# Rescheduling in a fused graph layer: the violation flag and first-row table in the sort's head phase, the bucket-base matmul, and a second layer norm split in two within each main step

A Trainium2 kernel in raw Bass, reviewed for correctness before it was run.

## The reference

~~~python
import numpy as np
import jax
import jax.numpy as jnp
def _softmax(x, axis=-1):
    return jax.nn.softmax(x, axis=axis)
def _gelu(x):
    return jax.nn.gelu(x, approximate=True)
def _silu(x):
    return jax.nn.silu(x)
def _sigmoid(x):
    return jax.nn.sigmoid(x)
def _layernorm(x, axis=-1, eps=1e-05):
    m = jnp.mean(x, axis=axis, keepdims=True)
    v = jnp.var(x, axis=axis, keepdims=True)
    return (x - m) / jnp.sqrt(v + eps)
def _scatter_add(tgt, idx, src, axis=0):
    return tgt.at[idx].add(src)
def _segment_sum(src, seg, n):
    return jax.ops.segment_sum(src, seg, n)
kernel_name = 'mk_gps_d1_gnn_r8_ea4e23'
def setup_inputs(seed: int=0):
    np.random.seed(seed)
    _w = jnp.asarray
    def _rec_inputs():
        import jax
        import jax.numpy as jnp
        _gk = jax.random.key(seed)
        x = -0.0002117 + 1 * jax.random.normal(jax.random.fold_in(_gk, 1), (12500, 256), jnp.float32)
        _s = jax.random.randint(jax.random.fold_in(_gk, 2), (100000,), 0, 12500, jnp.int32)
        _d = jax.random.randint(jax.random.fold_in(_gk, 3), (100000,), 0, 12500, jnp.int32)
        _loop = jnp.arange(12500, dtype=jnp.int32)
        src = jnp.concatenate([_s, _d, _loop])
        dst = jnp.concatenate([_d, _s, _loop])
        _o = jnp.argsort(dst, stable=True)
        src = src[_o]
        dst = dst[_o]
        edge_weight = jax.random.uniform(jax.random.fold_in(_gk, 12), (212500,), jnp.float32, 0.0, 1)
        return (x, src, dst, edge_weight)
    x, src, dst, edge_weight = _rec_inputs()
    def _L0_gnn_setup():
        import jax, jax.numpy as jnp
        import numpy as np
        N_NODES = 12500
        N_EDGES = 400000
        D_IN = 256
        D_OUT = 256
        key = jax.random.key(seed)
        k1, k2, k3, k4, k5 = jax.random.split(key, 5)
        x = jax.random.normal(k1, (N_NODES, D_IN), dtype=jnp.float32)
        weight = jax.random.normal(k2, (D_IN, D_OUT), dtype=jnp.float32) * (1.0 / np.sqrt(D_IN))
        adj_val = jax.random.uniform(k3, (N_EDGES,), dtype=jnp.float32)
        edge_row = jax.random.randint(k4, (N_EDGES,), 0, N_NODES, dtype=jnp.int32)
        edge_col = jax.random.randint(k5, (N_EDGES,), 0, N_NODES, dtype=jnp.int32)
        return {'x': x, 'weight': weight, 'adj_val': adj_val, 'edge_row': edge_row, 'edge_col': edge_col}
    _L0_gnn_all = _L0_gnn_setup()
    _L0_gnn_in = {k: v for k, v in _L0_gnn_all.items() if k in ('weight',)}
    del _L0_gnn_all
    def _L0_mix_setup():
        import jax, jax.numpy as jnp
        import numpy as np
        N, F, C, H = (32, 512, 256, 8)
        D = C // H
        EPS_ATTN = 1e-06
        EPS_LN = 1e-05
        def layer_norm(x, g, b):
            mu = jnp.mean(x, axis=-1, keepdims=True)
            var = jnp.var(x, axis=-1, keepdims=True)
            return (x - mu) * jax.lax.rsqrt(var + EPS_LN) * g + b
        key = jax.random.key(seed)
        ks = jax.random.split(key, 8)
        s = 1.0 / np.sqrt(C)
        return {'x': jax.random.normal(ks[0], (N, F, C), jnp.float32), 'Wqkv': jax.random.uniform(ks[1], (3 * C, C), jnp.float32, -s, s), 'ln1_g': jnp.ones((C,), jnp.float32), 'ln1_b': jnp.zeros((C,), jnp.float32), 'W1': jax.random.uniform(ks[2], (C, C), jnp.float32, -s, s), 'b1': jax.random.uniform(ks[3], (C,), jnp.float32, -s, s), 'W2': jax.random.uniform(ks[4], (C, C), jnp.float32, -s, s), 'b2': jax.random.uniform(ks[5], (C,), jnp.float32, -s, s), 'ln2_g': jnp.ones((C,), jnp.float32), 'ln2_b': jnp.zeros((C,), jnp.float32)}
    _L0_mix_all = _L0_mix_setup()
    _L0_mix_in = {k: v for k, v in _L0_mix_all.items() if k in ('Wqkv', 'ln1_g', 'ln1_b', 'W1', 'b1', 'W2', 'b2', 'ln2_g', 'ln2_b')}
    del _L0_mix_all
    def _L0_ffn_setup():
        import jax, jax.numpy as jnp
        import numpy as np
        B, S, D = (8, 512, 256)
        H = 4 * D
        CAPACITY = 0.5
        key = jax.random.key(seed)
        ks = jax.random.split(key, 6)
        x = jax.random.normal(ks[0], (B, S, D), dtype=jnp.float32)
        attention_mask = jnp.zeros((B, 1, 1, S), dtype=jnp.float32)
        wr = jax.random.normal(ks[1], (D, 1), dtype=jnp.float32) * 0.02
        br = jnp.zeros((1,), dtype=jnp.float32)
        w1 = jax.random.normal(ks[2], (D, H), dtype=jnp.float32) * 0.02
        b1 = jnp.zeros((H,), dtype=jnp.float32)
        w2 = jax.random.normal(ks[3], (H, D), dtype=jnp.float32) * 0.02
        b2 = jnp.zeros((D,), dtype=jnp.float32)
        return {'x': x, 'attention_mask': attention_mask, 'wr': wr, 'br': br, 'w1': w1, 'b1': b1, 'w2': w2, 'b2': b2}
    _L0_ffn_all = _L0_ffn_setup()
    _L0_ffn_in = {k: v for k, v in _L0_ffn_all.items() if k in ('attention_mask', 'wr', 'br', 'w1', 'b1', 'w2', 'b2')}
    del _L0_ffn_all
    return {'x': x, 'src': src, 'dst': dst, 'edge_weight': edge_weight, 'L0_gnn_weight': _L0_gnn_in['weight'], 'L0_mix_Wqkv': _L0_mix_in['Wqkv'], 'L0_mix_ln1_g': _L0_mix_in['ln1_g'], 'L0_mix_ln1_b': _L0_mix_in['ln1_b'], 'L0_mix_W1': _L0_mix_in['W1'], 'L0_mix_b1': _L0_mix_in['b1'], 'L0_mix_W2': _L0_mix_in['W2'], 'L0_mix_b2': _L0_mix_in['b2'], 'L0_mix_ln2_g': _L0_mix_in['ln2_g'], 'L0_mix_ln2_b': _L0_mix_in['ln2_b'], 'L0_ffn_attention_mask': _L0_ffn_in['attention_mask'], 'L0_ffn_wr': _L0_ffn_in['wr'], 'L0_ffn_br': _L0_ffn_in['br'], 'L0_ffn_w1': _L0_ffn_in['w1'], 'L0_ffn_b1': _L0_ffn_in['b1'], 'L0_ffn_w2': _L0_ffn_in['w2'], 'L0_ffn_b2': _L0_ffn_in['b2']}
def reference(x, src, dst, edge_weight, L0_gnn_weight, L0_mix_Wqkv, L0_mix_ln1_g, L0_mix_ln1_b, L0_mix_W1, L0_mix_b1, L0_mix_W2, L0_mix_b2, L0_mix_ln2_g, L0_mix_ln2_b, L0_ffn_attention_mask, L0_ffn_wr, L0_ffn_br, L0_ffn_w1, L0_ffn_b1, L0_ffn_w2, L0_ffn_b2):
    import jax
    import jax.numpy as jnp
    def _L0_gnn_ref(x, weight, adj_val, edge_row, edge_col):
        import jax, jax.numpy as jnp
        import numpy as np
        N_NODES = 12500
        N_EDGES = 400000
        D_IN = 256
        D_OUT = 256
        support = jnp.matmul(x, weight)
        msgs = adj_val[:, None] * support[edge_col]
        out = jax.ops.segment_sum(msgs, edge_row, num_segments=x.shape[0])
        return out
    def _L0_mix_ref(x, Wqkv, ln1_g, ln1_b, W1, b1, W2, b2, ln2_g, ln2_b):
        import jax, jax.numpy as jnp
        import numpy as np
        N, F, C, H = (32, 512, 256, 8)
        D = C // H
        EPS_ATTN = 1e-06
        EPS_LN = 1e-05
        def layer_norm(x, g, b):
            mu = jnp.mean(x, axis=-1, keepdims=True)
            var = jnp.var(x, axis=-1, keepdims=True)
            return (x - mu) * jax.lax.rsqrt(var + EPS_LN) * g + b
        n, f, c = x.shape
        qkv = jnp.einsum('nfc,oc->nfo', x, Wqkv)
        q, k, v = jnp.split(qkv, 3, axis=-1)
        q = q.reshape(n, f, H, D)
        k = k.reshape(n, f, H, D)
        v = v.reshape(n, f, H, D)
        q = jax.nn.elu(q) + 1.0
        k = jax.nn.elu(k) + 1.0
        kv = jnp.einsum('nshd,nshm->nhmd', k, v)
        ksum = jnp.sum(k, axis=1)
        z = 1.0 / (jnp.einsum('nlhd,nhd->nlh', q, ksum) + EPS_ATTN)
        t = jnp.einsum('nlhd,nhmd,nlh->nlhm', q, kv, z)
        t = t.reshape(n, f, c)
        x1 = layer_norm(t + x, ln1_g, ln1_b)
        h = jax.nn.gelu(jnp.einsum('nfc,oc->nfo', x1, W1) + b1, approximate=False)
        y = jnp.einsum('nfc,oc->nfo', h, W2) + b2
        return layer_norm(y + x1, ln2_g, ln2_b)
    def _L0_ffn_ref(x, attention_mask, wr, br, w1, b1, w2, b2):
        import jax, jax.numpy as jnp
        import numpy as np
        B, S, D = (8, 512, 256)
        H = 4 * D
        CAPACITY = 0.5
        b, s, d = x.shape
        weights = (jnp.einsum('bsd,do->bso', x, wr) + br)[..., 0]
        k = max(1, int(CAPACITY * s))
        kk = k - 1 if k > 1 else 1
        _, idx = jax.lax.top_k(weights, k)
        sel_idx = idx[:, :kk]
        sel = jnp.take_along_axis(x, sel_idx[:, :, None], axis=1)
        h = jax.nn.gelu(jnp.einsum('bkd,dh->bkh', sel, w1) + b1)
        y = jnp.einsum('bkh,hd->bkd', h, w2) + b2
        w_sel = jnp.take_along_axis(weights, sel_idx, axis=1)
        y = y * w_sel[..., None]
        batch_idx = jnp.arange(b)[:, None]
        processed = jnp.zeros_like(x).at[batch_idx, sel_idx].set(y)
        return processed + x
    xn = _layernorm(x, axis=-1)
    x = x + _L0_gnn_ref(xn, L0_gnn_weight, edge_weight, src, dst) + _L0_mix_ref(xn[None], L0_mix_Wqkv, L0_mix_ln1_g, L0_mix_ln1_b, L0_mix_W1, L0_mix_b1, L0_mix_W2, L0_mix_b2, L0_mix_ln2_g, L0_mix_ln2_b)[0]
    x = x + _L0_ffn_ref(_layernorm(x, axis=-1)[None], L0_ffn_attention_mask, L0_ffn_wr, L0_ffn_br, L0_ffn_w1, L0_ffn_b1, L0_ffn_w2, L0_ffn_b2)[0]
    return x
_drawn_inputs = setup_inputs
def setup_inputs(seed=0):
    import zlib
    import numpy as np
    out = dict(_drawn_inputs(seed))
    spreads = {'L0_mix_ln1_g': (1.0, 0.2),
     'L0_mix_ln1_b': (0.0, 0.1),
     'L0_mix_ln2_g': (1.0, 0.2),
     'L0_mix_ln2_b': (0.0, 0.1),
     'L0_ffn_b1': (0.0, 0.8),
     'L0_ffn_b2': (0.0, 0.8)}
    factors = {'L0_mix_Wqkv': 8.0,
     'L0_mix_b1': 8.0,
     'L0_mix_b2': 4.975,
     'L0_ffn_wr': 7.492,
     'L0_ffn_w1': 7.657,
     'L0_ffn_w2': 7.162}
    for name, (base, spread) in spreads.items():
        noise = np.random.default_rng([zlib.crc32(name.encode()), seed]).standard_normal(out[name].shape)
        drawn = base * np.exp(spread * noise) if base else spread * noise
        out[name] = jnp.asarray(drawn.astype(out[name].dtype))
    for name, factor in factors.items():
        out[name] = (out[name] * factor).astype(out[name].dtype)
    return out
~~~

## The kernel before

This version passed the check below.

Parts that the change does not touch are left out, as marked.

~~~python
import concourse.bass as bass
from concourse import mybir
from contextlib import ExitStack
import numpy as np
N, C, E, HEADS, HID, NQKV = 12500, 256, 212500, 8, 1024, 768
P = 128
CC = C // P
NT = (N + P - 1) // P
LASTROWS = N - (NT - 1) * P
KEEP = max(1, int(0.5 * N)) - 1
FP = -(-KEEP // (2 * P))
EPS_LN, EPS_ATTN = 1e-5, 1e-6
T = 13
SBE = T * P
NSB = -(-E // SBE)
EPAD = NSB * SBE
ETAIL = E - (NSB - 1) * SBE
PC = 7
S = 2 * PC
NPR = PC * P
V = 6
QD = 4
NQ = NSB // QD
GS = 256
GP = GS // 2
RW = C + 2
RG = 8
NGMAX = (EPAD + NSB * NT + NT * (GS - 1)) // GS
NGROUPS = 1 + NGMAX + RG + 1
GJ = -(-NGROUPS // P)
DUMPP = NGROUPS * GP
LEAST = SBE // 2
NDUMP = NPR - LEAST
DUMPS = 4
KB, BT = 4, 4
G = 7
NG = NT // G
CLEARS = NT + RG - 1
MIDSB = NT // 2 + 2
FIRST0 = 16
def gps_layer_kernel(nc, x, src, dst, edge_weight, gnn_w, wqkv, ln1_g, ln1_b, w1, b1, w2, b2,
# ... lines 42 to 44 left out
    ALU, ACT, AX = mybir.AluOpType, mybir.ActivationFunctionType, mybir.AxisListType
    ds = bass.ds
    SIGN = -2147483648
    NEWTON = 3 + 3 * 3
    brow_d = nc.dram_tensor("bucket_rows", [NSB, SBE], F16).ap()
    drel_d = nc.dram_tensor("slot_rows_in_window", [NSB, S * P], BF16).ap()
    xn_d = nc.dram_tensor("xn_rows", [NT * P, C], F32).ap()
    xnT_d = nc.dram_tensor("xn_transposed", [NT, P, C], F32).ap()
    sup_d = nc.dram_tensor("support_rows", [(NT + 1) * P, 3 * C], BF16).ap()
    qT_d = nc.dram_tensor("q_transposed", [NT, P, C], F32).ap()
    wmix_d = nc.dram_tensor("mix_weights", [P, 2 * CC * C], F32).ap()
    rows_d = nc.dram_tensor("sorted_rows", [2 * (DUMPP + DUMPS * NDUMP), RW], F32).ap()
    pairs_d = rows_d.rearrange("(q k) f -> q (k f)", k=2)
    gb_d = nc.dram_tensor("group_bucket", [GJ * P], I32).ap()
    with ExitStack() as ctx:
        def sb(name, shape, dt=F32):
            return ctx.enter_context(nc.sbuf_tensor(name, shape, dt))
        def sem(name):
            return ctx.enter_context(nc.semaphore(name))
# ... lines 64 to 118 left out
        real = sb("real", [P, 1])
        def part(at, *shape, of=acc):
            n = int(np.prod(shape))
            ap = of[:, at:at + n]
# ... lines 123 to 143 left out
        GC = G * C
# ... lines 145 to 213 left out
        ps = ctx.enter_context(nc.psum_tensor("ps", [P, 8, 512], F32))
        HT, TRI, SLOT, TPX, SUPP = 0, 1, 2, 6, 7
        PRM, TP, MSG, KVA, QPS, KVPS = 0, 1, 2, 4, 5, 6
        POS = 256
        TPS, XTPS, HPS, YPS = 4, 7, 7, 6
        GRP = 4
# ... lines 220 to 281 left out
        TAB = 6 + 16
        NA = NT // 2
        FRONT, BACK = 0, 2
# ... lines 285 to 324 left out
        def _(sp):
# ... lines 326 to 368 left out
            def browb_load(j, k, first=False):
                if not first:
                    sp.wait_ge(ohT_ready, QD * (j - 1) + k + 1)
                sp.dma_start(browb[:, k, :], brow_d[ds(QD * j + k, 1), :].to_broadcast([P, SBE])).then_inc(
                    browb_in[k], 16)
            def stage_out(s, g, i, more):
                sp.wait_ge(xn_ready, G * (g + 1))
                sp.dma_start(lanes(tiles_of(xn_d)[ds(g * G, G)]), x_g[s]).then_inc(xn_out[s], 16)
# ... lines 377 to 382 left out
            def sup_out(s, g):
                sp.wait_ge(spl_done, SPL0 + G * (g + 1))
                sp.dma_start(lanes(tiles_of(sup_d[0:NT * P])[ds(g * G, G)]), sup_g[s]).then_inc(xg_out[s], 16)
            def head_step(i, more, first=False):
                for s in range(2):
                    for j in (2, 3):
# ... lines 389 to 405 left out
            for s in range(2):
                sp.wait_ge(xg_out[s], 32 * (1 + NG // 2))
                sp.wait_ge(xn_out[s], 16 * (NG // 2))
            sp.wait_ge(first_ready, 2)
            def window(i, k):
                first = sp.value_load(firstb[0:1, ds(i, 1)], min_val=0, max_val=N - 1)
# ... lines 412 to 425 left out
            def x_back(m, last=False):
                sp.dma_start(xb[:, 0, :], x[ds(2 * P * m, P), :]).then_inc(x_in, 16)
                if last:
                    sp.dma_start(xb[0:LASTROWS, 1, :], x[(NT - 1) * P:N, :]).then_inc(x_in, 16)
                else:
                    sp.dma_start(xb[:, 1, :], x[ds(2 * P * m + P, P), :]).then_inc(x_in, 16)
            def step(h, k, att=None, last_att=False, mix=None, front=False, mid=False, back=False):
                i = 2 * h + k
                static = isinstance(i, int)
# ... lines 435 to 441 left out
                if more:
                    sp.wait_ge(t_mm, mix + 1)
                    qT_load(mix + 1)
                if not static or i + 2 < NSB:
# ... lines 446 to 465 left out
                if more:
                    sp.wait_ge(xnb_read, mix + 1)
                    xnb_load(mix + 1)
                if mid:
                    sp.wait_ge(mix_done, MIX0 + 2 * (mix - 1))
                    x_back(mix - 1, isinstance(mix, int) and mix == NA)
            sp.wait_ge(tabs_done, 1)
            window(0, 0)
            for u in range(2):
                att_load(u, u)
            sp.wait_ge(flag_ready, 2)
            sp.sem_inc(cleared_first, FIRST0)
            early = sp.value_load(meta[0:1, 3:4], min_val=1, max_val=CLEARS)
# ... lines 479 to 495 left out
            for k in range(2):
                sp.wait_ge(scat[k], 16 * PC * (NSB // 2))
            steps = sp.value_load(meta[0:1, 1:2], min_val=1, max_val=NGMAX // RG + 1)
            with sp.Fori(0, steps) as i:
                for k in range(KB):
# ... lines 501 to 538 left out
        def _(pool):
# ... lines 540 to 550 left out
            g.memset(ones_b[:, :], 1.0).then_inc(iotas, 1)
            g.memset(onesf[:, :], 1.0).then_inc(iotas, 1)
            g.memset(maskc[:, :], 1.0).then_inc(iotas, 1)
            g.memset(kvb[:, :, :], 0.0).then_inc(iotas, 1)
# ... lines 555 to 578 left out
            pool.wait_ge(meta_ready, 1)
            pool.wait_ge(flag_ready, 2)
            pool.wait_ge(first_ready, 2)
            pool.wait_ge(clear_ok, 1)
            wide = pool.value_load(meta[0:1, 2:3], min_val=0, max_val=NSB)
            def step(h, k, att=None, last_att=False, mix=None, front=False, mid=False, back=False):
                i = 2 * h + k
                first = isinstance(i, int) and i == 0
                pool.wait_ge(pos_ready, i + 1)
                pool.wait_ge(meta_out, i + 1)
                pool.wait_ge(ds_out, i + 1)
                if isinstance(i, int) and i == MIDSB:
                    pool.wait_ge(clear_ok, 2)
                pool.sem_inc(passed, 1)
                with pool.If(wide > 0):
                    g.tensor_tensor(dsg[:, :], dslot[:, k, :], firstb[:, ds(i, 1)].to_broadcast([P, S]),
                                    ALU.add).then_inc(dsg_ready, 1)
                    pool.wait_ge(dsg_ready, i + 1)
# ... lines 597 to 604 left out
                        g.tensor_tensor(r, g3[:, 0:C], g3[:, C:2 * C], ALU.add).then_inc(gadd, 1)
                        pool.wait_ge(gadd, 2 * (S * i + s) + 1)
                        pool.sem_inc(passed, 1)
                        g.tensor_tensor(r, r, g3[:, 2 * C:3 * C], ALU.add).then_inc(gadd, 1)
                        pool.wait_ge(gadd, 2 * (S * i + s) + 2)
                        pool.sem_inc(passed, 1)
                for c in range(PC):
                    pool.wait_ge(row_ready, ROW0 + PC * i + c + 1)
                    pool.sem_inc(passed, 1)
                    g.indirect_dma_start(pairs_d, bass.IndirectOffsetOnAxis(posu[:, PC * k + c:PC * k + c + 1], 0),
                                         rowbuf[:, S * k + 2 * c:S * k + 2 * c + 2, :].rearrange("p a b -> p (a b)"),
                                         None).then_inc(scat[k], 16)
                    if c == 2 and not first:
                        pool.wait_ge(scat[1 - k], 16 * PC * (h + k))
                        pool.sem_inc(rows_left, 1)
                    if c == 3 and back:
                        pool.wait_ge(x_in, 32 * (mix - 1))
                        pool.sem_inc(passed, 1)
                        g.tensor_tensor(xb, xb, vec[:, LN2B:LN2B + 1, :].to_broadcast([P, 2, C]),
                                        ALU.add).then_inc(xb_ready, 1)
            step(0, 0)
            step(0, 1)
            with pool.Fori(1, NA // 2) as h:
                for k in range(2):
                    step(h, k)
            blocks_of_main(pool, step, attention=False)
            pool.sem_inc(acc_done, ACC0)
            pool.wait_ge(gb_in, 16)
            g.iota(bits[:, :, :], [[2, 16], [0, 6]], base=0, channel_multiplier=0).then_inc(bits_ready, 1)
            pool.wait_ge(mix_done, MIX0 + 2 * NA)
            steps = pool.value_load(meta[0:1, 1:2], min_val=1, max_val=NGMAX // RG + 1)
            with pool.Fori(0, steps) as i:
                for k in range(KB):
# ... lines 638 to 683 left out
        def _(pe):
# ... lines 685 to 698 left out
            pe.wait_ge(wraw_in, 112)
            for job, (rows, c) in enumerate((([0, 1, 2, 3], 0), ([4, 5], 0), ([0, 1, 2, 3], 1), ([4, 5], 1))):
                blocks(job, [wraw[:, r, c * P:(c + 1) * P] for r in rows])
            for job, at in ((4, 6), (5, 8)):
                blocks(job, [wraw[:, at + r, c * P:(c + 1) * P] for c in range(CC) for r in range(2)])
            for k, tab in enumerate((fbkt, floc, rew, fdrel)):
                if k == 2:
                    pe.wait_ge(ew_in, 48)
                else:
                    pe.wait_ge(raw_ready, (2, 4, 0, 6)[k])
                for q in range(4):
                    n = min(4, T - 4 * q)
                    blocks(6 + 4 * k + q, [tab[:, (4 * q + r) * P:(4 * q + r + 1) * P] for r in range(n)])
            pe.wait_ge(tab_read, TAB)
            pe.wait_ge(viol_ready, 1)
            mm(ps[0:1, TRI, 0:1], tk[:, 0:1], onesf[:, 0:1], start=True, stop=True).then_inc(viol_mm, 1)
            pe.wait_ge(flag_ready, 1)
            pe.wait_ge(first_ready, 1)
            mm(ps[:, TRI, 0:NSB], onesf[:, :], pball[:, :], start=True, stop=True).then_inc(first_mm, 1)
            pe.wait_ge(first_ready, 2)
            def slot_bounds(start, stop):
                for b in range(4):
                    for u in range(2):
                        last = mm(ps[:, SLOT + b, 208 * u:208 * u + 208], zeros_b[:, 0:P], zeros_b[:, :],
                                  start=start and u == 0, stop=stop and u == 1)
                return last
            def kv_bounds(start, stop):
                for u in range(2):
                    last = mm(ps[:, KVA, u * (P + 1):(u + 1) * (P + 1)], zeros_b[:, 0:P], zeros_b[:, 0:P + 1],
                              start=start and u == 0, stop=stop and u == 1)
                return last
            slot_bounds(True, False)
            def heads(j, par):
                pe.wait_ge(ohT_ready, QD * (j + 1))
                pe.wait_ge(scan_done, j)
# ... lines 734 to 736 left out
                last.then_inc(ht_mm, 1)
            def bases(j):
                pe.wait_ge(pairs_ready, j + 1)
                pe.wait_ge(bias_ready, j)
                mm(ps[:, TRI, 0:QD], tri, small[:, 2, :], start=True, stop=True).then_inc(tri_mm, 1)
            def slots(j, k):
                pe.wait_ge(prod_made, 2 * QD + QD * j + k + 1)
# ... lines 744 to 755 left out
            def support(i, s, t):
                n = 2 * G * i + G * s + t
                if t + 1 < G:
                    xn_transpose(i, s, t + 1)
                pe.wait_ge(xnT_ready, XNT0 + n + 1)
                pe.wait_ge(sup_ready, SUP0 + n)
                for c in range(CC):
                    last = mm(ps[:, SUPP, 0:C], xnT_g[s][:, t, c * P:(c + 1) * P], gw_s[:, c, :],
                              start=c == 0, stop=c == CC - 1)
                last.then_inc(sup_mm, 1)
            def quad(j, par, more=True, tile=lambda k: None):
                if more:
                    heads(j + 1, 1 - par)
                for k in range(QD):
                    slots(j, k)
                    tile(k)
                if more:
                    bases(j + 1)
            pe.wait_ge(w_in, 16 * 6)
            heads(0, 0)
            bases(0)
            with pe.Fori(0, NG // 2) as i:
                for s in range(2):
                    xn_transpose(i, s, 0)
                    quad(4 * i + 2 * s, 0, tile=lambda k: support(i, s, k))
                    quad(4 * i + 2 * s + 1, 1, tile=lambda k: support(i, s, QD + k) if QD + k < G else None)
            for j in range(2 * NG, NQ):
                quad(j, j % 2, more=j + 1 < NQ)
            slot_bounds(False, True).then_inc(slot_mm, 1)
            pe.wait_ge(g_ready, 2)
            mm(ps[:, HT, 0:NT], tabl[:, 0, :], tabl[:, 1, 0:NT], start=True, stop=True)
            mm(ps[:, HT, P:P + 1], tri, gcol[:, :], start=True, stop=True).then_inc(cs_mm, 1)
            pe.wait_ge(g_ready, 3)
            mm(ps[0:1, HT, P + 1:P + 2], tabl[:, 13, 0:1], onesf[:, 0:1], start=True, stop=True).then_inc(cs_mm, 1)
            pe.wait_ge(slotr_ready, 4)
            for q in range(4):
# ... lines 792 to 794 left out
            pe.wait_ge(d_ready, 1)
            mm(ps[:, TRI, 0:NSB], tabl[:, 2, :], tabl[:, 3, :], start=True, stop=True).then_inc(delta_mm, 1)
            pe.wait_ge(slots_done, 4)
            pe.wait_ge(del_ready, 1)
# ... lines 799 to 809 left out
            def positions(i):
                pe.wait_ge(g_made, i + 1)
                pe.sem_inc(passed, 1)
                q = ps[:, TP, POS:POS + 3 * PC]
                mm(q, ident_b[:, :], qtab[:, :, :].rearrange("p c v -> p (c v)"), start=True, stop=False)
                for c in range(PC):
                    last = mm(ps[:, TP, POS + 3 * c:POS + 3 * c + 3], gq[:, c * P:(c + 1) * P],
                              delt[:, ds(i, 1), :].rearrange("p a v -> p (a v)"), start=False, stop=c == PC - 1)
                last.then_inc(pos_mm, 1)
# ... lines 819 to 874 left out
            def mlp_down(m):
                pe.wait_ge(h_ready, H0 + 2 * (m + 1))
                pe.wait_ge(y_left, m + 1)
                for u in range(2):
# ... lines 879 to 881 left out
                    for c in range(CC):
                        mm(ps[:, YPS, u * C + c * P:u * C + (c + 1) * P], x1T[:, c, u * P:(u + 1) * P], diag_g1[:, c, :],
                           start=False, stop=False)
                    last = mm(ps[:, YPS, u * C:(u + 1) * C], onesf[0:1, :], vec[0:1, B2, :], start=False, stop=True)
                last.then_inc(y_mm, 1)
            def step(h, k, att=None, last_att=False, mix=None, front=False, mid=False, back=False):
                i = 2 * h + k
                static = isinstance(i, int)
# ... lines 890 to 893 left out
                if front:
                    if static and mix == 0:
                        pe.wait_ge(kvb_ready, 1)
                        pe.wait_ge(wmix_in, 16)
# ... lines 898 to 940 left out
            blocks_of_main(pe, step)
            pe.wait_ge(mix_done, MIX0 + 2 * NA)
            pe.wait_ge(row_ready, ROW0 + PC * NSB)
            steps = pe.value_load(meta[0:1, 1:2], min_val=1, max_val=NGMAX // RG + 1)
# ... lines 945 to 1007 left out
        def _(act):
            A = nc.scalar.activation
# ... lines 1010 to 1059 left out
            def ranks(j, par):
                act.wait_ge(bias_ready, j + 1)
                act.wait_ge(prod_made, QD * (j + 1))
                for k in range(QD):
                    A(rts[:, par, k, :], buf[:, k * P:(k + 1) * P], ACT.Identity,
                      bias=small[:, 3, k:k + 1]).then_inc(rts_ready, 1)
            def group(i, s, more=True):
                ranks(4 * i + 2 * s, 0)
                xnT_tile(i, s, 0)
# ... lines 1069 to 1102 left out
            def elu_parts(n, u):
# ... lines 1104 to 1111 left out
                A(vext[:, u, :, 0:P], ps[:, KVPS + u, C:2 * C].rearrange("p (c f) -> p c f", c=CC), ACT.Copy,
                  scale=maskc[:, ds(n, 1)]).then_inc(elu_a, 1)
            def step(h, k, att=None, last_att=False, mix=None, front=False, mid=False, back=False):
                i = 2 * h + k
                more = not isinstance(i, int) or i + 2 < NSB
# ... lines 1117 to 1126 left out
                if mid:
                    act.wait_ge(x1T_mm, mix)
                    A(x1T.rearrange("p c r -> p (c r)"), ps[:, XTPS, :], ACT.Copy).then_inc(x1T_ready, 1)
                evict(i, k, 1)
# ... lines 1131 to 1136 left out
                if mid:
                    act.wait_ge(h_mm, mix)
                    for m in range(CC):
                        A(hT[:, m, :], ps[:, HPS, m * C:(m + 1) * C], ACT.Gelu,
# ... lines 1141 to 1146 left out
                if front:
                    act.wait_ge(norm_ready, NORM0 + mix + 1)
                    for u in range(2):
                        A(x1[:, u, :], y2[:, u, :], ACT.Identity, scale=rs[:, FRONT + u:FRONT + u + 1],
                          bias=nb[:, FRONT + u:FRONT + u + 1]).then_inc(x1_ready, 1)
                if front and not mid:
                    A(spare[:, :], one[:, :], ACT.Gelu).then_inc(passed, 1)
            act.wait_ge(tabs_done, 1)
# ... lines 1155 to 1162 left out
            def hidden(i, s):
                for m in range(HID // P):
                    act.wait_ge(fh_mm, 8 * i + m + 1)
                    A(fhT[:, s, m, :], ps[:, 2 + m % 2, 0:C], ACT.Gelu_apprx_tanh,
                      bias=fb1_c[:, m:m + 1]).then_inc(fh_ready, 1)
            act.wait_ge(mix_done, MIX0 + 2 * NA)
            steps = act.value_load(meta[0:1, 1:2], min_val=1, max_val=NGMAX // RG + 1)
            with act.Fori(0, steps) as i:
                for k in range(KB):
# ... lines 1172 to 1194 left out
        def _(dve):
# ... lines 1196 to 1222 left out
            v.sem_inc(elu_v, ELUV0)
            v.sem_inc(mix_done, MIX0)
            v.sem_inc(y_left, 1)
            v.sem_inc(t_read, TREAD0)
# ... lines 1227 to 1241 left out
            v.tensor_scalar(fdrel[96:P, ETAIL:SBE], fdrel[96:P, ETAIL:SBE], notlast[96:P, 0:1], None,
                            ALU.mult).then_inc(raw_ready, 1)
            dve.wait_ge(raw_ready, 6)
            chain.inc(v.tensor_reduce(tk[:, 1:2], fdrel, AX.X, ALU.max))
            chain.inc(v.tensor_reduce(tk[:, 2:3], fdrel, AX.X, ALU.min))
            chain.wait()
            v_link(v.tensor_scalar(tk[:, 1:2], tk[:, 1:2], float(P - 1), None, ALU.is_gt))
            v_link(v.tensor_scalar(tk[:, 2:3], tk[:, 2:3], 0.0, None, ALU.is_lt))
            v.tensor_tensor(tk[:, 0:1], tk[:, 1:2], tk[:, 2:3], ALU.max).then_inc(viol_ready, 1)
            v.tensor_scalar(pball[:, :], ident[:, :], d0f[:, 0:1], None, ALU.mult).then_inc(first_ready, 1)
            v_link(v.memset(qtab[:, :, :], 0.0))
            v_link(v.tensor_copy(qtab[:, :, 0], lane[:, 0:1].to_broadcast([P, PC])))
            v_link(v.tensor_scalar(qtab[:, :, 1], cols[:, 0:PC], float(P), None, ALU.mult))
            v_link(v.memset(buf[:, 0:1], 0.0))
            v_link(v.tensor_scalar(real[:, :], lane[:, :], float(NT), None, ALU.is_lt))
            dve.wait_ge(viol_mm, 1)
            v.tensor_copy(meta[0:1, 2:3], ps[0:1, TRI, 0:1]).then_inc(flag_ready, 1)
            dve.wait_ge(first_mm, 1)
            v.tensor_copy(firstb[:, :], ps[:, TRI, 0:NSB]).then_inc(first_ready, 1)
            def bucket_rows(j, par, k):
                dve.wait_ge(browb_in[k], 16 * (j + 1))
                dve.wait_ge(ht_mm, j + 1)
                v.tensor_scalar(ohT[:, QD * par + k, :], browb[:, k, :], lane[:, 0:1], None,
                                ALU.is_equal).then_inc(ohT_ready, 1)
            def quad_counts(j):
                dve.wait_ge(ht_mm, HT0 + j + 1)
                dve.wait_ge(rts_ready, QD * j)
                v.tensor_tensor_scan(buf[:, 1:QD * P + 1], one[:, 0:1].to_broadcast([P, QD * P]), ps[:, HT, :], 0.0,
                                     ALU.mult, ALU.add).then_inc(scan_done, 1)
                dve.wait_ge(scan_done, j + 1)
                lo = buf[:, 0:QD * P].rearrange("p (k e) -> p k e", k=QD)[:, :, 0]
                hi = buf[:, 1:QD * P + 1].rearrange("p (k e) -> p k e", k=QD)[:, :, P - 1]
                cnt, twos = small[:, 0, :].bitcast(I32), small[:, 1, :].bitcast(I32)
                v_link(v.scalar_tensor_tensor(cnt, hi, 1.0, lo, ALU.add, ALU.subtract))
# ... lines 1276 to 1278 left out
            def quad_bases(j):
                dve.wait_ge(tri_mm, j + 1)
                lo = buf[:, 0:QD * P].rearrange("p (k e) -> p k e", k=QD)[:, :, 0]
                v.tensor_copy(pball[:, ds(QD * j, QD)], ps[:, TRI, 0:QD]).then_inc(passed, 1)
                v.scalar_tensor_tensor(small[:, 3, :], ps[:, TRI, 0:QD], 2.0, lo, ALU.mult,
                                       ALU.subtract).then_inc(bias_ready, 1)
            def quad_slots(j, par):
# ... lines 1286 to 1301 left out
            def group_norm(i, s):
# ... lines 1303 to 1309 left out
                chain.wait()
                if not (isinstance(i, int) and 2 * i + s == 0):
                    dve.wait_ge(xn_ready, G * (2 * i + s))
                inv_sqrt(mvs[:, :, 1], rs[:, :], newt[:, 0, 0:G], newt[:, 1, 0:G])
                v.scalar_tensor_tensor(nb[:, :], mvs[:, :, 0], -1.0, rs[:, :], ALU.mult, ALU.mult).then_inc(norm_ready, 1)
            dve.wait_ge(wraw_in, 112)
            dve.wait_ge(consts, 7)
# ... lines 1317 to 1321 left out
            v_link(v.tensor_tensor(b1_c[:, :], b1_c[:, :], b1_more[:, :], ALU.add))
            for c in range(CC):
                v_link(v.tensor_scalar(diag_g1[:, c, :], ident[:, :], g1_c[:, c:c + 1], None, ALU.mult))
            dve.wait_ge(wmix_out, 16)
            dve.wait_ge(tab_mm, 6)
            for j in range(2):
                for k in range(QD):
                    bucket_rows(j, j, k)
            dve.wait_ge(tab_read, 6 + 4)
            dve.wait_ge(tab_mm, 6 + 4)
            v_link(v.memset(dupA, 0.0))
            for d in range(1, T):
                same = dupe[:, d:T, :]
                v_link(v.tensor_tensor(same, bktA[:, d:T, :], bktA[:, 0:T - d, :], ALU.is_equal))
                v_link(v.tensor_tensor(dupA[:, d:T, :], dupA[:, d:T, :], same, ALU.add))
            quad_counts(0)
            quad_bases(0)
            group_norm(0, 0)
            dve.wait_ge(tab_mm, TAB)
            with dve.Fori(0, NG // 2 - 1) as i:
                chain.enter(i, 2 * (2 * G + NEWTON + 4))
                for s in range(2):
                    quad(4 * i + 2 * s, 0)
                    group_norm(i + s, 1 - s)
                    quad(4 * i + 2 * s + 1, 1)
            chain.leave(NG // 2 - 1)
            for j in range(2 * NG - 4, NQ):
                if j == 2 * NG - 3:
                    group_norm(NG // 2 - 1, 1)
                quad(j, j % 2, left=NQ - j)
            incl, before_b, tot, runs, xm, dlt, d1, d2 = (tabl[:, k, :] for k in (1, 0, 4, 5, 6, 7, 3, 8))
# ... lines 1353 to 1359 left out
            v_link(v.tensor_copy(gcol[:, :], grp.bitcast(I32)))
            v.tensor_scalar(before_b, onesf[:, :], gcol[:, 0:1], None, ALU.mult).then_inc(g_ready, 1)
            v.tensor_scalar(incl, cols[:, :], lane[:, 0:1], None, ALU.is_ge).then_inc(g_ready, 1)
            v_link(v.tensor_copy(xm.bitcast(I32), cols[:, :]))
# ... lines 1364 to 1371 left out
            v_link(v.tensor_copy(cs, ps[:, HT, 0:NT]))
            v_link(v.tensor_scalar(tk[:, 3:4], cs[:, NT - 1:NT], float(GS), float(GS), ALU.mult, ALU.add))
            v_link(v.tensor_scalar(pf_row[:, 0:NT], cs[0:1, :], float(GS), None, ALU.mult))
            v_link(v.tensor_scalar(pf_row[:, NT:], cols[0:1, 0:RG - 1], float(GS), tk[0:1, 3:4], ALU.mult, ALU.add))
            lastg, early_b = tabl[:, 13, 1:2], tabl[:, 13, 0:1]
            v_link(v.tensor_scalar(lastg, gcol[:, :], float(GP), float(-GP), ALU.mult, ALU.add))
# ... lines 1378 to 1381 left out
            v_link(v.tensor_scalar(early_b[0:1, :], ps[0:1, HT, P + 1:P + 2], 1.0, None, ALU.min))
            v_link(v.tensor_scalar(meta[0:1, 3:4], early_b[0:1, :], float(CLEARS - 1), 1.0, ALU.mult, ALU.add))
            v_link(v.tensor_scalar(lastg[0:1, :], early_b[0:1, :], -1.0, 1.0, ALU.mult, ALU.add))
            v_link(v.tensor_scalar(pf_late, pf_row, lastg[0:1, 0:1], None, ALU.mult))
            v.sem_inc(flag_ready, 1)
            v_link(v.tensor_copy(meta[:, 0:1], cs[:, NT - 1:NT]))
            v_link(v.tensor_scalar(meta[:, 1:2], cs[:, NT - 1:NT], float(RG - 1), None, ALU.add))
            v_link(v.tensor_scalar(meta[:, 1:2], meta[:, 1:2], 3, None, ALU.logical_shift_right))
            v.sem_inc(meta_ready, 1)
            v_link(v.tensor_scalar(pbc[:, :], ps[:, HT, P:P + 1], float(GP), float(GP), ALU.mult, ALU.add))
# ... lines 1392 to 1409 left out
            dve.wait_ge(delta_mm, 1)
            v_link(v.tensor_copy(dlt.bitcast(I32), ps[:, TRI, 0:NSB]))
            for k, m in enumerate((255, 0xFF00, -65536)):
                v_link(v.tensor_scalar(d2.bitcast(I32), dlt.bitcast(I32), m, None, ALU.bitwise_and))
# ... lines 1414 to 1439 left out
            def rows_one_hot(k, a, b):
                return v.tensor_scalar(oht[:, a * P:b * P], drb[:, k, a * P:b * P], lane[:, 0:1], None, ALU.is_equal)
            def places(i, k):
                dve.wait_ge(pos_mm, i + 1)
                v.tensor_reduce(posf[:, :], ps[:, TP, POS:POS + 3 * PC].rearrange("p (c v) -> p c v", v=3), AX.X,
                                ALU.add).then_inc(pos_read, 1)
                dve.wait_ge(pos_read, i + 1)
# ... lines 1447 to 1477 left out
            def norm_factors(a, n):
                inv_sqrt(mvs[:, a:a + n, 1], rs[:, a:a + n], newt[:, 0, a:a + n], newt[:, 1, a:a + n])
            def attention(m):
                dve.wait_ge(t_mm, m + 1)
# ... lines 1482 to 1492 left out
                        rz[:, 8 * u:8 * u + 8].rearrange("p (c h) -> p c h", c=CC).unsqueeze(3).to_broadcast(
                            [P, CC, 4, 32]), ALU.mult).then_inc(t_read, 1)
                dve.wait_ge(t_read, TREAD0 + 2 * (m + 1))
                dve.wait_ge(xnb_in, 16 * (m + 1))
                v.tensor_tensor(y2, y2, xnb, ALU.add).then_inc(xnb_read, 1)
                dve.wait_ge(xnb_read, m + 1)
                norm_stats(FRONT, [y2[:, u, :] for u in range(2)])
            def rows_y(u):
                return ps[:, YPS, u * C:(u + 1) * C]
            def second_stats(m):
                dve.wait_ge(y_mm, m + 1)
                norm_stats(BACK, [rows_y(u) for u in range(2)])
            def first_factors(m):
                v.scalar_tensor_tensor(nb[:, FRONT:FRONT + 2], mvs[:, FRONT:FRONT + 2, 0], -1.0, rs[:, FRONT:FRONT + 2],
                                       ALU.mult, ALU.mult).then_inc(norm_ready, 1)
            def second_norm(m):
                rows = [acc[:, ds(2 * C * m + C * u, C)] for u in range(2)]
                for u in range(2):
                    chain.inc(v.scalar_tensor_tensor(rows[u], rows_y(u), mvs[:, BACK + u, 0:1], vec[:, LN2G, :],
                                                     ALU.subtract, ALU.mult))
                chain.wait()
                v.sem_inc(y_left, 1)
                dve.wait_ge(xb_ready, m + 1)
                for u in range(2):
                    v.scalar_tensor_tensor(rows[u], rows[u], rs[:, BACK + u:BACK + u + 1], xb[:, u, :],
                                           ALU.mult, ALU.add).then_inc(mix_done, 1)
            MIXED = 3 + 4 + 4 + NEWTON + 2
            def step(h, k, att=None, last_att=False, mix=None, front=False, mid=False, back=False):
                i = 2 * h + k
                static = isinstance(i, int)
                left = NSB if not static else NSB - i
                dve.wait_ge(exp_mm, EXP0 + PC * i)
                rows_one_hot(k, 8, S).then_inc(ohtB_ready, 1)
                if left > 2:
                    dve.wait_ge(meta_out, i + 1)
                    dve.wait_ge(ds_out, i + 1)
                    sorted_meta(i + 2, k)
                if left > 1:
                    dve.wait_ge(pos_mm, i + 1)
                    pair_runs(i + 1)
                if front:
                    attention(mix)
                if back:
                    second_stats(mix - 2)
                if front or back:
                    norm_factors(FRONT if front else BACK, 2 * (front + back))
                if front:
                    first_factors(mix)
                if back:
                    second_norm(mix - 2)
                if left > 3:
                    dve.wait_ge(perm_mm, i + 3)
                    prepare(i + 3)
                if att is not None:
                    elu(2 * att, 0, k, h)
                if left > 1:
                    dve.wait_ge(drb_in[1 - k], 16 * (h + 1 + k))
                    dve.wait_ge(exp_mm, EXP0 + PC * i + 4)
                    rows_one_hot(1 - k, 0, 8).then_inc(ohtA_ready, 1)
                if att is not None:
                    elu(2 * att + 1, 1, k, h)
                if left > 1:
                    dve.wait_ge(rows_left, i + 2)
                    places(i + 1, 1 - k)
                if last_att:
                    kv_blocks()
            prepare(0)
            for i in range(2):
                sorted_meta(i, i)
                prepare(i + 1)
                if i == 0:
                    pair_runs(0)
            dve.wait_ge(drb_in[0], 16)
            rows_one_hot(0, 0, 8).then_inc(ohtA_ready, 1)
            places(0, 0)
            dve.wait_ge(w_in, 16 * 6)
            blocks_of_main(dve, step, chain, MIXED)
            dve.wait_ge(exp_mm, EXP0 + PC * NSB)
            steps = dve.value_load(meta[0:1, 1:2], min_val=1, max_val=NGMAX // RG + 1)
            with dve.Fori(0, steps) as i:
                for k in range(KB):
# ... lines 1574 to 1606 left out
            inv_sqrt(mv[:, :, 1], rstd[:, :], newt_t[:, 0, :], newt_t[:, 1, :])
            v_link(v.tensor_reduce(tk[:, 5:6], vec2[:, WR, :], AX.X, ALU.add))
            v_link(v.tensor_scalar(scr[:, 0:NT], mv[:, :, 0], tk[:, 5:6], None, ALU.mult))
            v_link(v.tensor_tensor(wts[:, :], wts[:, :], scr[:, 0:NT], ALU.subtract))
            v_link(v.tensor_tensor(wts[:, :], wts[:, :], rstd[:, :], ALU.mult))
            v_link(v.tensor_scalar(wts[:, :], wts[:, :], br_c[:, 0:1], None, ALU.add))
            def normed(out, col, tile):
                return v.tensor_scalar(out, acc[:, ds(col, C)], mv[:, ds(tile, 1), 0], rstd[:, ds(tile, 1)],
                                       ALU.subtract, ALU.mult)
            wm, pen = scr[:, 0:NT], scr[:, NT:2 * NT]
# ... lines 1617 to 1644 left out
            gt, eqm = ohb[:, 0, 0:NT], ohb[:, 1, 0:NT]
            v_link(v.tensor_scalar(gt, wm, tk[:, 3:4], None, ALU.is_gt))
            v.tensor_scalar(eqm, wm, tk[:, 3:4], None, ALU.is_equal).then_inc(cnt_ready, 1)
            dve.wait_ge(cnt_mm, 17)
            v_link(v.tensor_reduce(tk[:, 4:5], ps[:, 0, 0:NT], AX.X, ALU.add))
            v_link(v.tensor_scalar(tk[:, 4:5], tk[:, 4:5], -1.0, float(KEEP), ALU.mult, ALU.add))
            def prefix(total, low, e0):
                a, b_, d = scr[:, NT:2 * NT], scr[:, 2 * NT:3 * NT], 1
# ... lines 1653 to 1659 left out
                v_link(v.tensor_tensor(a, a, low, ALU.add))
                return a, b_
            e0 = scr[:, 3 * NT:4 * NT]
            a, _ = prefix(ps[:, 1, 0:NT], ps[:, 2, 0:NT], e0)
            v_link(v.tensor_scalar(a, a, tk[:, 4:5], None, ALU.is_lt))
            v_link(v.tensor_tensor(a, a, eqm, ALU.mult))
            v_link(v.tensor_tensor(a, a, gt, ALU.add))
# ... lines 1667 to 1731 left out
_INS = ["x", "src", "dst", "edge_weight", "L0_gnn_weight", "L0_mix_Wqkv", "L0_mix_ln1_g", "L0_mix_ln1_b",
        "L0_mix_W1", "L0_mix_b1", "L0_mix_W2", "L0_mix_b2", "L0_mix_ln2_g", "L0_mix_ln2_b", "L0_ffn_wr",
        "L0_ffn_br", "L0_ffn_w1", "L0_ffn_b1", "L0_ffn_w2", "L0_ffn_b2"]
def kernel(**inputs):
# ... lines 1736 to 1741 left out
    for name in _INS:
        a = _np.ascontiguousarray(inputs[name])
        arrays[f"in_{name}"] = a
        args.append(nc.dram_tensor(f"in_{name}", a.shape, _mybir.dt.from_np(a.dtype), kind="ExternalInput").ap())
    args.append(nc.dram_tensor("out_rows", (N, C), _mybir.dt.float32, kind="ExternalOutput").ap())
# ... lines 1747 to 1750 left out
~~~

## The change

The change takes stalls out of both long phases. In the head phase the Vector engine builds its first one-hot rows and duplicate counts before it collects the violation flag and the first-row table. The flag gets its own PSUM column, so TensorE can issue both small matmuls back to back, and in the first quad of a pair the base matmul now precedes the quad's last support tile. In the main phase the second layer norm empties its PSUM bank at the start of a step and does its final scale-and-add at the end, and GpSimd prepares the residual rows earlier to match.

~~~diff
--- before.py
+++ after.py
@@ -616,9 +616,9 @@
                                          None).then_inc(scat[k], 16)
                     if c == 2 and not first:
                         pool.wait_ge(scat[1 - k], 16 * PC * (h + k))
                         pool.sem_inc(rows_left, 1)
-                    if c == 3 and back:
+                    if c == 0 and back:
                         pool.wait_ge(x_in, 32 * (mix - 1))
                         pool.sem_inc(passed, 1)
                         g.tensor_tensor(xb, xb, vec[:, LN2B:LN2B + 1, :].to_broadcast([P, 2, C]),
                                         ALU.add).then_inc(xb_ready, 1)
@@ -710,13 +710,11 @@
                     n = min(4, T - 4 * q)
                     blocks(6 + 4 * k + q, [tab[:, (4 * q + r) * P:(4 * q + r + 1) * P] for r in range(n)])
             pe.wait_ge(tab_read, TAB)
             pe.wait_ge(viol_ready, 1)
-            mm(ps[0:1, TRI, 0:1], tk[:, 0:1], onesf[:, 0:1], start=True, stop=True).then_inc(viol_mm, 1)
-            pe.wait_ge(flag_ready, 1)
+            mm(ps[0:1, TRI, POS:POS + 1], tk[:, 0:1], onesf[:, 0:1], start=True, stop=True).then_inc(viol_mm, 1)
             pe.wait_ge(first_ready, 1)
             mm(ps[:, TRI, 0:NSB], onesf[:, :], pball[:, :], start=True, stop=True).then_inc(first_mm, 1)
-            pe.wait_ge(first_ready, 2)
             def slot_bounds(start, stop):
                 for b in range(4):
                     for u in range(2):
                         last = mm(ps[:, SLOT + b, 208 * u:208 * u + 208], zeros_b[:, 0:P], zeros_b[:, :],
@@ -767,13 +765,15 @@
                 if more:
                     heads(j + 1, 1 - par)
                 for k in range(QD):
                     slots(j, k)
+                    if k == QD - 1 and more:
+                        bases(j + 1)
                     tile(k)
-                if more:
-                    bases(j + 1)
             pe.wait_ge(w_in, 16 * 6)
             heads(0, 0)
+            pe.wait_ge(first_ready, 2)
+            pe.wait_ge(flag_ready, 1)
             bases(0)
             with pe.Fori(0, NG // 2) as i:
                 for s in range(2):
                     xn_transpose(i, s, 0)
@@ -1253,12 +1253,8 @@
             v_link(v.tensor_copy(qtab[:, :, 0], lane[:, 0:1].to_broadcast([P, PC])))
             v_link(v.tensor_scalar(qtab[:, :, 1], cols[:, 0:PC], float(P), None, ALU.mult))
             v_link(v.memset(buf[:, 0:1], 0.0))
             v_link(v.tensor_scalar(real[:, :], lane[:, :], float(NT), None, ALU.is_lt))
-            dve.wait_ge(viol_mm, 1)
-            v.tensor_copy(meta[0:1, 2:3], ps[0:1, TRI, 0:1]).then_inc(flag_ready, 1)
-            dve.wait_ge(first_mm, 1)
-            v.tensor_copy(firstb[:, :], ps[:, TRI, 0:NSB]).then_inc(first_ready, 1)
             def bucket_rows(j, par, k):
                 dve.wait_ge(browb_in[k], 16 * (j + 1))
                 dve.wait_ge(ht_mm, j + 1)
                 v.tensor_scalar(ohT[:, QD * par + k, :], browb[:, k, :], lane[:, 0:1], None,
@@ -1333,8 +1329,12 @@
             for d in range(1, T):
                 same = dupe[:, d:T, :]
                 v_link(v.tensor_tensor(same, bktA[:, d:T, :], bktA[:, 0:T - d, :], ALU.is_equal))
                 v_link(v.tensor_tensor(dupA[:, d:T, :], dupA[:, d:T, :], same, ALU.add))
+            dve.wait_ge(viol_mm, 1)
+            v.tensor_copy(meta[0:1, 2:3], ps[0:1, TRI, POS:POS + 1]).then_inc(flag_ready, 1)
+            dve.wait_ge(first_mm, 1)
+            v.tensor_copy(firstb[:, :], ps[:, TRI, 0:NSB]).then_inc(first_ready, 1)
             quad_counts(0)
             quad_bases(0)
             group_norm(0, 0)
             dve.wait_ge(tab_mm, TAB)
@@ -1504,26 +1504,31 @@
                 norm_stats(BACK, [rows_y(u) for u in range(2)])
             def first_factors(m):
                 v.scalar_tensor_tensor(nb[:, FRONT:FRONT + 2], mvs[:, FRONT:FRONT + 2, 0], -1.0, rs[:, FRONT:FRONT + 2],
                                        ALU.mult, ALU.mult).then_inc(norm_ready, 1)
-            def second_norm(m):
+            def second_norm(m, part):
                 rows = [acc[:, ds(2 * C * m + C * u, C)] for u in range(2)]
+                if part == 1:
+                    dve.wait_ge(xb_ready, m + 1)
+                    for u in range(2):
+                        v.scalar_tensor_tensor(rows[u], rows[u], rs[:, BACK + u:BACK + u + 1], xb[:, u, :],
+                                               ALU.mult, ALU.add).then_inc(mix_done, 1)
+                    return
                 for u in range(2):
                     chain.inc(v.scalar_tensor_tensor(rows[u], rows_y(u), mvs[:, BACK + u, 0:1], vec[:, LN2G, :],
                                                      ALU.subtract, ALU.mult))
                 chain.wait()
                 v.sem_inc(y_left, 1)
-                dve.wait_ge(xb_ready, m + 1)
-                for u in range(2):
-                    v.scalar_tensor_tensor(rows[u], rows[u], rs[:, BACK + u:BACK + u + 1], xb[:, u, :],
-                                           ALU.mult, ALU.add).then_inc(mix_done, 1)
             MIXED = 3 + 4 + 4 + NEWTON + 2
             def step(h, k, att=None, last_att=False, mix=None, front=False, mid=False, back=False):
                 i = 2 * h + k
                 static = isinstance(i, int)
                 left = NSB if not static else NSB - i
                 dve.wait_ge(exp_mm, EXP0 + PC * i)
                 rows_one_hot(k, 8, S).then_inc(ohtB_ready, 1)
+                if back:
+                    second_stats(mix - 2)
+                    second_norm(mix - 2, 0)
                 if left > 2:
                     dve.wait_ge(meta_out, i + 1)
                     dve.wait_ge(ds_out, i + 1)
                     sorted_meta(i + 2, k)
@@ -1531,16 +1536,12 @@
                     dve.wait_ge(pos_mm, i + 1)
                     pair_runs(i + 1)
                 if front:
                     attention(mix)
-                if back:
-                    second_stats(mix - 2)
                 if front or back:
                     norm_factors(FRONT if front else BACK, 2 * (front + back))
                 if front:
                     first_factors(mix)
-                if back:
-                    second_norm(mix - 2)
                 if left > 3:
                     dve.wait_ge(perm_mm, i + 3)
                     prepare(i + 3)
                 if att is not None:
@@ -1553,8 +1554,10 @@
                     elu(2 * att + 1, 1, k, h)
                 if left > 1:
                     dve.wait_ge(rows_left, i + 2)
                     places(i + 1, 1 - k)
+                if back:
+                    second_norm(mix - 2, 1)
                 if last_att:
                     kv_blocks()
             prepare(0)
             for i in range(2):
~~~

## The check

The check is the build for the chip, then a run in the instruction-level simulator with its race detector on. The run must end, and the outputs must be finite and agree with the reference within bounds. The ways it can end:

A. it passes
B. a data race: two accesses to the same memory (SBUF, PSUM or DRAM) that nothing orders, a PSUM bank conflict among them
C. a semaphore race: a wait that different increments can meet, or an increment or clear that is not ordered with a wait and can change what the wait sees
D. deadlock or hang: instructions wait on each other for ever, whether the build finds the cycle, the simulator stops, or the run times out
E. NaN or inf turns up in an output or on the way
F. wrong values: finite, but they differ from the reference by more than the check allows
G. a read of memory that was never written or still holds another tile's data, or an access out of bounds
H. the build refuses the kernel: no space, an operand or instruction that the hardware rules do not allow, or a check of the builder such as low-precision accumulation
I. the chip stops the program with an error

## The review, before the run

**Bank TRI in the head phase (least trusted).**
- Before, TensorE wrote the flag to column 0, waited on `pe.wait_ge(flag_ready, 1)`, and only then wrote `ps[:, TRI, 0:NSB]`. That wait is gone from this place.
- Now the flag goes to `ps[0:1, TRI, POS:POS + 1]`, column 256. After `pe.wait_ge(first_ready, 1)` the next matmul writes columns 0..127 on all 128 partitions (NSB = 128).
- The Vector engine reads column 256 after `dve.wait_ge(viol_mm, 1)` only; its wait on `first_mm` comes after that read.
- `first_ready` reaches 1 at the `pball` write, well before the flag read. So nothing orders the flag read with the second matmul, in either direction.
- The bytes are disjoint, and `start=True` clears bits rather than data, so the value survives. HT is already read that way after a second `start=True`.
- But both accesses fall in one 2 KiB bank, and both touch partitions 0-31. The Trainium skill's page "PSUM — Partial Sum Buffer" makes bank × quadrant the unit of collision, whatever the columns.
- In time the matmul probably finishes long before the read, because the one-hot rows and 24 duplicate-count operations come first. A checker that follows semaphores does not rely on that.
- Elsewhere the kernel mostly treats a bank as the unit: SUPP uses half a bank and still waits for `sup_ready`, and `hidden` alternates banks 2 and 3. If the detector compares bytes only, this place passes.

**Later use of TRI.** `bases(0)` now follows `first_ready` 2 and `flag_ready` 1, so it is ordered after both Vector reads. Safe.

**Operands of the two small matmuls.** In the code shown, `tk[:, 0:1]` is not rewritten before the flag read. `pball` is rewritten only in `quad_bases`, after `dve.wait_ge(first_mm, 1)`. Safe.

**Vector work that now runs before `viol_mm`.** `bucket_rows` keeps its `wmix_out` and `tab_mm` 6 waits; the duplicate loop keeps `tab_read` 10 and `tab_mm` 10. If scratch overlaps the raw tables, those waits must now suffice alone. Their exact counts suggest they do, but the allocation is not shown.

**Head-phase deadlock.** TensorE issues both small matmuls before `heads(0,0)`, and `ohT_ready` comes from Vector code ahead of the moved waits. No cycle.

**`bases(j + 1)` before the last tile.** Only the first quad of a pair changes, since the second has no tile at k = 3 (`QD + k < G` gives 7 < 7). Its pair counts need `heads(j + 1)` and `ranks(j)`, neither of which visibly needs that tile.

**YPS in the main phase.**
- `second_stats` now waits on `y_mm` ≥ mix − 1 at the start of the step.
- ACT rewrites `x1T` on `x1T_mm` alone, so the earlier `mlp_down`, which reads `x1T`, must precede that transpose on TensorE. Its result should not need later Vector work of the same step.
- `y_left` still rises once per block, after `chain.wait()`. The chain total is unchanged.

**Split norm.** Part 1 reads `rows` after part 0's chain wait, and `rs[:, BACK]` after `norm_factors`. Only the next step rewrites that `rs`.

**`xb` and the step cycle.**
- GpSimd at c = 0 needs `x_in` 32·(mix − 1), from SP's previous step.
- SP waited there for `mix_done`, now raised after `places`, which needs `rows_left` from c = 2 of that same previous step.
- In the current step part 1 needs `xb_ready` from c = 0, and `places` needs c = 2. Both run forward; no cycle. `x_back` still waits for the old `xb` to be consumed.

**Numerics, bounds, build.** The arithmetic is the same; column 256 and all shapes are legal.

A 0.33, B 0.51, C 0.02, D 0.08, E 0.01, F 0.02, G 0.01, H 0.01, I 0.01

Forecast: B

## The result

The version failed with a data race.

~~~text
PsumBankConflict: PSUM bank conflict (core 0): DVE READ(ps) and the earlier PE WRITE(ps) both use PSUM bank 1, partitions 0-31, and nothing orders them: the earlier instruction is PE instruction #74 and engine DVE is only synchronized with PE instructions through #73. Two engines may not access one 2048-byte PSUM bank within the same 32-partition quadrant at the same time, reads included and whether or not their bytes overlap (here partitions 0-127 on PE and 0-0 on DVE): the bank is one single-ported RAM per partition and the hardware does not arbitrate. On trn2 the NEFF runs to completion and NRT reports TRAINIUM_NC_ERROR_TYPE_PSUM_COLLISION (NRT_EXEC_COMPLETED_WITH_ERR, code 1004), a colliding read can return corrupted data and a colliding Activation or DVE write is mostly dropped; measured for every pairing of a PE write, an Activation read or write and a DVE read or write in one block, clean across quadrants and across banks. Order the two with a semaphore wait, or put them on different banks. (neuron-cc's scheduler fences such pairs, in a pass concourse does not run; Tile serializes the accesses to each PSUM bank.)
Prior Instruction I-8828 :  PE Matmult wait:S[first_ready]>=1 out=[dt.float32@ps_set+512:[[4096, 128], [1, 128]]] in=[dt.float32@pball_set:[[128, 128], [1, 128]], dt.float32@onesf_set:[[128, 128], [1, 128]]] start_tensor_calc=True stop_tensor_calc=True tile_size=(128, 128) tile_position=(0, 0)  update:S[first_mm]++1
Current Instruction I-14437 : DVE TensorCopy wait:S[viol_mm]>=1 out=[dt.int32@meta_set+2:[[4, 1], [1, 1]]] in=[dt.float32@ps_set+768:[[4096, 1], [1, 1]]]  update:S[flag_ready]++1
~~~

## The repair

A later version passed the same check. Against the failing version:

~~~diff
--- before.py
+++ after.py
@@ -1324,21 +1324,20 @@
                 for k in range(QD):
                     bucket_rows(j, j, k)
             dve.wait_ge(tab_read, 6 + 4)
             dve.wait_ge(tab_mm, 6 + 4)
             v_link(v.memset(dupA, 0.0))
             for d in range(1, T):
                 same = dupe[:, d:T, :]
                 v_link(v.tensor_tensor(same, bktA[:, d:T, :], bktA[:, 0:T - d, :], ALU.is_equal))
                 v_link(v.tensor_tensor(dupA[:, d:T, :], dupA[:, d:T, :], same, ALU.add))
-            dve.wait_ge(viol_mm, 1)
+            dve.wait_ge(first_mm, 1)
             v.tensor_copy(meta[0:1, 2:3], ps[0:1, TRI, POS:POS + 1]).then_inc(flag_ready, 1)
-            dve.wait_ge(first_mm, 1)
             v.tensor_copy(firstb[:, :], ps[:, TRI, 0:NSB]).then_inc(first_ready, 1)
             quad_counts(0)
             quad_bases(0)
             group_norm(0, 0)
             dve.wait_ge(tab_mm, TAB)
             with dve.Fori(0, NG // 2 - 1) as i:
                 chain.enter(i, 2 * (2 * G + NEWTON + 4))
                 for s in range(2):
                     quad(4 * i + 2 * s, 0)
~~~

## Why

**The fault.** PSUM bank TRI holds two small results of the head phase. TensorE writes the violation flag with `mm(ps[0:1, TRI, POS:POS + 1], tk[:, 0:1], onesf[:, 0:1], start=True, stop=True).then_inc(viol_mm, 1)`. It then waits on `pe.wait_ge(first_ready, 1)` and writes `ps[:, TRI, 0:NSB]`, which raises `first_mm`.

The Vector engine collects the flag after `dve.wait_ge(viol_mm, 1)` and waits on `first_mm` only afterwards. Its flag read is therefore ordered behind the first matmul and not behind the second.

Nothing holds the second matmul back until the read is done either. `first_ready` reaches 1 when `pball` is written, which is far ahead of the flag read in Vector order. Before the change, `pe.wait_ge(flag_ready, 1)` stood between the two matmuls and closed this gap. The change moved that wait to just before `bases(0)`.

**How the message comes about.**
- The write is at `ps_set+512` with 128 columns. A bank is 512 fp32 values, so this is bank 1, columns 0 to 127; NSB = 128.
- The read is at `ps_set+768`, which is 512 + 256: bank 1, column 256 (POS), partition 0.
- The write covers partitions 0-127, so both use the quadrant of partitions 0-31. The bytes are disjoint, but the rule concerns bank and quadrant.
- The tool names the second matmul as PE instruction #74 and says that DVE is synchronized through #73 only. This fits `viol_mm` covering the flag matmul and nothing later.

Giving the flag its own column kept its value from being overwritten. It did not put the two accesses in different banks.

**The repair.** The Vector engine now executes `dve.wait_ge(first_mm, 1)` ahead of the flag read, and the wait on `viol_mm` is gone.
- The read is now ordered after the second matmul, which is the pair the tool reported.
- Dropping `viol_mm` is sound because the flag matmul comes earlier on the same engine. The Trainium skill's TensorE page says that matmuls start and complete in program order.
- TensorE's later write to TRI in `bases(0)` still follows `pe.wait_ge(first_ready, 2)` and `pe.wait_ge(flag_ready, 1)`, so it comes after both Vector reads.
- No cycle appears. In Vector order the `pball` write that raises `first_ready` to 1 comes first and the wait on `first_mm` later. The second matmul needs only that earlier increment and what the flag matmul already needed.

This cures the fault: the missing order now exists. The two matmuls can still be issued back to back.

**Lines that have nothing to do with it.** The repair leaves the split `second_norm`, the residual add at `c == 0` and the earlier `bases(j + 1)` as they were, and that version passed. It also keeps column POS, and needs it: in column 0 the second matmul would overwrite the flag before this later read. Going back to `pe.wait_ge(flag_ready, 1)` between the matmuls would also order the pair, at the price of the stall (not run).

**Not settled.** The message shows that no order exists; it does not show that the two accesses overlapped in time. The check stopped at this conflict, and the passing run speaks for the rest of the change only together with the repair.

## On a chip

It could do harm: the Trainium skill's page "PSUM — Partial Sum Buffer" says that a TensorE write and a VectorE access in one bank and quadrant at the same time raise `PSUM_COLLISION` (status 1004), even at disjoint columns, and that the colliding read mostly gets wrong data. The code allows the overlap, because if the Vector engine is already waiting at `viol_mm`, the flag matmul releases it while the second matmul has its `first_ready` wait already met. Whether the two meet in practice was not run.

## The review in hindsight

The review forecast B and named the failing pair. The deciding step was to list what each engine waits for around the two matmuls: the read "after `dve.wait_ge(viol_mm, 1)` only", and `first_ready` at 1 "well before the flag read". With the collision unit taken as bank and quadrant, distinct columns could not save it.

One step is weak: "In time the matmul probably finishes long before the read, because the one-hot rows and 24 duplicate-count operations come first." It looks at the Vector side only. TensorE issues the flag matmul after `pe.wait_ge(tab_read, TAB)`, with TAB = 6 + 16 = 22. The duplicate loop waits only for `tab_read` and `tab_mm` at 6 + 4 = 10. The Vector engine may thus reach `viol_mm` first and be released just as the second matmul is free to run. Comparing 22 with 10 would have shown that the waits do not establish that timing.

The line "If the detector compares bytes only, this place passes" left room that the check's own ending B, which names a PSUM bank conflict, did not support.

## What to carry to other kernels

When a wait between two matmuls into one PSUM bank is removed, check every Vector or Scalar access of that bank against every matmul into it that may be in flight, not just against the one that made the data. Separate columns keep a finished value from being overwritten but do not separate the accesses, because on trn2 the unit is the 2 KiB bank within a 32-partition quadrant. Where several small results share a bank, check that the reader waits for the last matmul's semaphore before its first read (matmuls complete in program order) or that each matmul issued after a read waits for that read, and that the next matmul into the bank waits for the last read.
